# Decayed linear attention with group norm, then a top-4 expert layer

A Trainium2 kernel in raw Bass, and a series of changes to it. Each change is traced through the code, then its result is given.

The kernel handles two sequences of 1024 tokens in tiles of 128. It normalises and transposes the rows, projects them in eight steps per sequence with float32r high and low parts, scans the decayed products on the vector engine, projects the result with `wo`, and adds it to `x2`. A router then picks four of 64 experts per token, and sixteen groups of expert pairs run beside a shared expert. All eight PSUM banks are allocated once and reused under several names, such as `ps_t`, `ps_y` and `ps_l`. Each engine runs its own program, and counted semaphores such as `xlo_ready`, `rows_copied` and `x2_done` order the writers and readers of each bank and buffer.

## The inputs

The reference program's inputs, by name, type and shape:

~~~text
L0_attn_x: float32 [2, 1024, 512]
L0_attn_Wr: float32 [512, 512]
L0_attn_Wk: float32 [512, 512]
L0_attn_Wv: float32 [512, 512]
L0_attn_Wo: float32 [512, 512]
L0_attn_decay: float32 [512]
L0_attn_gn_weight: float32 [512]
L0_attn_gn_bias: float32 [512]
L0_ffn_w_router: float32 [64, 512]
L0_ffn_w_gate: float32 [64, 512, 384]
L0_ffn_w_up: float32 [64, 512, 384]
L0_ffn_w_down: float32 [64, 384, 512]
L0_ffn_w_sh_gate: float32 [512, 384]
L0_ffn_w_sh_up: float32 [512, 384]
L0_ffn_w_sh_down: float32 [384, 512]
~~~

## The kernel

This version passes the check below. Parts that the changes do not touch are left out, as marked.

~~~python
from contextlib import ExitStack
import concourse.bass as bass
from concourse import mybir
F32 = mybir.dt.float32
F32R = mybir.dt.float32r
U32 = mybir.dt.uint32
I32 = mybir.dt.int32
BF16 = mybir.dt.bfloat16
ALU = mybir.AluOpType
ACT = mybir.ActivationFunctionType
AX = mybir.AxisListType
P = 128
SEQS, T, D = 2, 1024, 512
TOKENS = SEQS * T
KC = D // P
TILES = T // P
HALF = 512
STEPS = KC * T // HALF
E, TOPK, I, C = 64, 4, 384, 64
IC = I // P
ROW = D + E
LN_EPS = 1e-5
SENTINEL, TAKEN = -3.0e38, -3.3e38
NORMS = 2 * TILES + 1
MEMBER = 4096.0
GROUPS = E // 4
W = KC * I
SLOTS = 3
PIECES = 1
FILL = 2 * PIECES * 16
ADD = 16
LEAD = 4
TAIL = 3
SHARED = TOKENS // P - LEAD
LATE = TOKENS // P - LEAD
def moe_block(nc, x, wr, wk, wv, wo, decay, gn_w, gn_b, w_router, w_gate, w_up, w_down,
              sh_gate, sh_up, sh_down, out):
    xw_dram = nc.dram_tensor("xw_dram", [TOKENS, ROW], F32, kind="Internal").ap()
    xt_dram = nc.dram_tensor("xt_dram", [TOKENS // P, P, D], F32, kind="Internal").ap()
    with ExitStack() as ctx:
        def sem(name):
            return ctx.enter_context(nc.semaphore(name))
        def sem2(name):
            return [sem(f"{name}{u}") for u in range(2)]
        bank = [ctx.enter_context(nc.psum_tensor(f"bank{i}", [P, 512], F32)) for i in range(8)]
        ps_r, ps_k, ps_v, ps_t = bank[0:2], bank[2:4], bank[4:6], bank[6:8]
        ps_y, ps_l, ps_mean = [ps_r[0], ps_v[0], ps_r[1], ps_v[1]], ps_k, ps_k[1]
        ps_g, ps_u, ps_xt, ps_ht, ps_d = bank[0:2], bank[2:4], bank[4], bank[5], bank[6:8]
        ps_tok = ps_ht[:, I:I + P]
        start = (nc.sbuf_base + 63) // 64 * 64
        top = [start]
        def room(size):
            at = top[0]
            top[0] += size
            return at
        def tile(name, shape, dt=F32, at=None):
            size = 4
            for n in shape[1:]:
                size *= n
            return nc.alloc_sbuf_tensor_at(name, shape, dt, offset=room((size + 31) // 32 * 32) if at is None else at)
        K4 = 4 * T
        ident = tile("ident", [P, P])
        ident_half = tile("ident_half", [P, P], BF16)
        mean_mat = tile("mean_mat", [P, P])
        ones = tile("ones", [P, 1])
        minus_half = tile("minus_half", [P, 1])
        dec = tile("dec", [P, 5, KC])
        gnw_sb, gnb_sb = tile("gnw_sb", [P, KC]), tile("gnb_sb", [P, KC])
        ramp_at = room(HALF * 4)
        ramp = tile("ramp", [P, HALF], at=ramp_at)
        router_sb = tile("router_sb", [P, KC, E])
        wo_at = room(2 * KC * D * 4)
        wo_hi, wo_lo = (tile(f"wo_{n}", [P, KC, D], F32R, at=wo_at + i * KC * D * 4) for i, n in enumerate(("hi", "lo")))
        row_w, row_b = tile("row_w", [P, D]), tile("row_b", [P, D])
        w_at = [room(2 * 3 * W * 4) for _ in range(2)]
        assert 3 * 2 * KC * P == 2 * W
        w_parts = tile("w_parts", [P, KC, 3, 2, KC, P], F32R, at=w_at[0])
        w_hi, w_lo = ([w_parts[:, :, i, side, :, :] for i in range(3)] for side in range(2))
        ring_at = w_at[0] + 16 * K4
        RING = 4
# ... lines 81 to 83 left out
        x_at = (xhi_at, w_at[0] + 12 * K4)
        x_hi, x_lo = ([tile(f"x_{part}{h}", [P, KC, HALF], F32R, at=x_at[h] + side * 2 * K4) for h in range(2)]
                      for side, part in enumerate(("hi", "lo")))
        scale_at, inv_at, out_at = room(4 * K4), room(4 * K4), room(8 * K4)
# ... lines 88 to 162 left out
        w_sb = [tile(f"w_sb{n}", [P, 3, 2, W], at=a) for n, a in enumerate(w_at)]
        xg = [[tile(f"xg{r}{u}", [P, ROW], at=wo_at + (2 * r + u) * ROW * 4) for u in range(2)] for r in range(2)]
        ctx.enter_context(nc.sbuf_tensor("arena", [P, (arena_end - nc.sbuf_base + 3) // 4], F32))
        def place(p, k):
            return p % (SLOTS + 1 if k < 2 else SLOTS)
        def uses(p, k):
            return p // (SLOTS + 1 if k < 2 else SLOTS)
        def matrix(p, e, k):
            return extra[k][e][:, :] if place(p, k) == SLOTS else w_sb[place(p, k)][:, k, e, :]
        def pair_bank(j, u):
            return ps_d[j == GROUPS - 1 and u == 1]
        def in_parts(j, u):
            return j + u <= SHARED
        def gate_up(p, e, k):
            return matrix(p, e, k).rearrange("p (c n) -> p c n", c=KC)
        def down(p, e):
            return matrix(p, e, 2).rearrange("p (c n) -> p c n", c=IC)
        sh_gu = [sh_sb[:, w, :].rearrange("p (c n) -> p c n", c=KC) for w in range(2)]
        sh_dn = sh_sb[:, 2, :].rearrange("p (c n) -> p c n", c=IC)
        def fill_matrix(eng, p, k, experts=range(2)):
            for e in experts:
                src = (w_gate, w_up, w_down)[k][p * 2 + e].rearrange("(p c) n -> p (c n)", p=P)
                for h in range(PIECES):
                    cols = slice(h * W // PIECES, (h + 1) * W // PIECES)
                    eng.dma_start(matrix(p, e, k)[:, cols], src[:, cols]).then_inc(w_full[k][place(p, k)], 16)
        def chunk(ap, c, n=KC):
            return ap.rearrange("p (m c) -> p c m", c=n)[:, c, :]
        BATCHES = range(3, SHARED + 1, 3)
        def landed(j, u):
            return (2 * j + 1 + u + sum(b < j + u for b in BATCHES)) * ADD
        def turned_stores(i):
            return 16 * len(range(i, LATE, 4))
        def need(eng, s, v):
            if v > 0:
                eng.wait_ge(s, v)
# ... lines 198 to 253 left out
        def xin_place(n):
            if n < TILES and n not in (4, 5):
                i = n % 6
                return ring[i], ring_full[i], 16 * (n // 6 + 1)
            if n < TILES:
                return xin[n % 2], xin_full[n % 2], 16
            i, u = divmod(n - TILES, 3)
            return xin[u], xin_full[u], 16 * (i + 1 + (u < 2))
        def xc_place(n):
            i = n % RING if n < TILES else (n - TILES) // 2
            before = 2 if i < 2 else 1
            return x2[n], ring_full[i], 16 * (before + (n // RING if n < TILES else TILES // RING) + 1)
        def tile_part(x, n):
            h, i = divmod(n % TILES, TILES // 2)
            return x[h][:, :, i * P:(i + 1) * P]
        def split(ap, k):
            return ap[:, k, :].rearrange("p (c m) -> p c m", m=P)
        def turned_after(s):
            return {0: (4,), 1: (5, 6), 2: (7,)}.get(s, ())
        class Steps:
            def __init__(self, eng, s):
                self.eng, self.s, self.base, self.n = eng, s, 0, 0
            def then(self, ins, apart=False):
                self.n += 1
                ins.then_inc(self.s, 1)
                self.eng.wait_ge(self.s, self.base + self.n)
                if apart:
                    self.eng.nop(nofuse=True)
        block = ctx.enter_context(nc.Block())
        @block.sync
        def _(sp):
            def load_x(n, place):
                dst, full, _ = place(n)
                sp.dma_start(dst[:, :], x[n * P:(n + 1) * P, :]).then_inc(full, 16)
            def load_matrix(p, k):
                if k < 2 and p > SLOTS:
                    sp.wait_ge((g_ready, u_ready)[k][p % 2], p // 2 - 1)
                fill_matrix(sp, p, k)
            def load_down(p):
                sp.wait_ge(d_ready[(p - SLOTS) % 2], (p - SLOTS) // 2 + 1)
                fill_matrix(sp, p, 2)
            def load_shared_tile(t):
                if t >= 2:
                    sp.wait_ge(u_ready[2], t + LEAD - 1)
                sp.dma_start(xS[t % 2][:, :, :].rearrange("p c t -> p (c t)"),
                             xt_dram[t]).then_inc(xS_full[t % 2], 16)
# ... lines 300 to 303 left out
            for i, w in enumerate((wr, wv, wk)):
                sp.dma_start(raw[i][:, :, :], w.rearrange("(p c) n -> p c n", c=KC)).then_inc(raw_in[i], 16)
            sp.dma_start(gnw_sb[:, :], gn_w.rearrange("(c p) -> p c", p=P), allow_slow_non_contiguous=True).then_inc(vectors_in, 16)
            sp.dma_start(gnb_sb[:, :], gn_b.rearrange("(c p) -> p c", p=P), allow_slow_non_contiguous=True).then_inc(vectors_in, 16)
            sp.dma_start(raw[3][:, :, :], wo.rearrange("(c p) n -> p c n", p=P)).then_inc(raw_in[3], 16)
            for n in range(4, 6):
                load_x(n, xin_place)
# ... lines 311 to 327 left out
            def load_second_rows(c):
                n = TILES + 2 * c
                sp.wait_ge(vscaled, STEPS + KC + c + 1)
                sp.dma_start(x2_second[:, 2 * c:2 * c + 2, :],
                             x[n * P:(n + 2) * P, :].rearrange("(a p) m -> p a m", p=P)).then_inc(xc_place(n)[1], 16)
# ... lines 333 to 375 left out
        def _(pool):
            seq = Steps(pool, pool_seq)
            pool.iota(pos_i[:, :], pattern=[[1, T]], base=0, channel_multiplier=0).then_inc(const_ready, 1)
            pool.memset(minus_half[:, :], -0.5)
            pool.memset(ident[:, :], 0.0).then_inc(ident_steps, 1)
            pool.wait_ge(ident_steps, 1)
            pool.affine_select(out=ident[:, :], in_=ident[:, :], compare_op=ALU.not_equal, fill=1.0,
                               base=0, pattern=[[-1, P]], channel_multiplier=1).then_inc(ident_steps, 1)
            norms = [0]
            def powers(count):
                for _ in range(count):
                    n = norms[0]
                    pool.wait_ge(var_ready, n + 1)
                    pool.tensor_tensor(rstd[n % 4][:, :], var_eps[n % 4][:, :], minus_half[:, :],
                                       ALU.pow).then_inc(rstd_ready, 1)
                    norms[0] += 1
            powers(1)
            pool.memset(mean_mat[:, :], 1.0 / P)
            pool.memset(ones[:, :], 1.0).then_inc(const_ready, 1)
            powers(3)
            for i in (0, 2):
                for c in range(KC):
                    if c == 0:
                        pool.wait_ge(hi_ready, i + 1)
                    ins = pool.tensor_tensor(w_lo[i][:, :, c, :], split(raw[i], c), w_hi[i][:, :, c, :].bitcast(F32), ALU.subtract)
                ins.then_inc(lo_ready, 1)
            powers(2)
            def scale_step(s):
                u, b, c = s % 2, s // STEPS, s % KC
                h = s % STEPS // KC
                t = slice(h * HALF, (h + 1) * HALF)
                pool.wait_ge(vcopy_done, s + 1)
                if b == 0:
# ... lines 409 to 412 left out
            def out_low(s):
                u, c, h = s % 2, s % KC, s % STEPS // KC
                t = slice(h * HALF, (h + 1) * HALF)
                pool.wait_ge(outhi_done, s + 1)
                pool.tensor_tensor(out_lo[:, c, t], r_sb[u][:, :], out_hi[:, c, t].bitcast(F32),
                                   ALU.subtract).then_inc(outlo_done, 1)
            def add_row(n):
                b = n // TILES
                _, full, value = xc_place(n)
                pool.wait_ge(row_ready, b + 1)
                pool.wait_ge(full, value)
                pool.tensor_tensor(x2[n][:, :], x2[n][:, :], row[:, :], ALU.add).then_inc(xrow_done, 1)
            def mask_weights(b):
                pool.wait_ge(exp_done, b + 1)
                pool.wait_ge(mask_ready, 2 * (b + 1))
                pool.tensor_tensor(wgt[:, :, :], wgt[:, :, :], mask[:, :, :], ALU.mult).then_inc(masked, 1)
            def scale_weights(b):
                pool.wait_ge(sums_ready, b + 1)
                pool.tensor_tensor(wgt[:, :, :], wgt[:, :, :], wsum[:, :, :].to_broadcast([P, TILES, E]),
                                   ALU.mult).then_inc(wgt_ready, 1)
# ... lines 433 to 440 left out
            def store_weights(b):
                pool.wait_ge(wgt_ready, b + 1)
                pool.dma_start(xw_dram[b * T:(b + 1) * T, D:ROW].rearrange("(i p) e -> p i e", p=P),
                               wgt[:, :, :]).then_inc(wgt_stored, 16)
            for s in range(STEPS):
# ... lines 446 to 448 left out
                if s == 1:
# ... lines 450 to 453 left out
                    pool.iota(ramp[:, :], pattern=[[-1, HALF]], base=TOKENS, channel_multiplier=0,
                              allow_small_or_imprecise_dtypes=True).then_inc(const_ready, 1)
                if s:
                    out_low(s - 1)
# ... lines 458 to 487 left out
            def gather(j, u):
                need(pool, xg_turned[u], j - 1)
                need(pool, wcol_ready[u], j - 1)
                pool.indirect_dma_start(out=xg[j % 2][u][:, :], out_offset=None, in_=xw_dram[:, :],
                                        in_offset=bass.IndirectOffsetOnAxis(ap=pair_idx[:, 2 * j + u:2 * j + u + 1], axis=0),
                                        ).then_inc(xg_full[j % 2][u], 16)
# ... lines 494 to 523 left out
            for j in range(GROUPS):
# ... lines 525 to 529 left out
                add_group(j)
            pool.wait_ge(added, landed(GROUPS - 1, 1))
        @block.scalar
        def _(act):
            def turned_x(n):
                bank_n = n % 2 if n < TILES else 1
                act.wait_ge(xn_turned, n + 1)
                if n == TILES:
                    act.wait_ge(k_ready, STEPS)
                act.activation(tile_part(x_hi, n), ps_t[bank_n][:, :].rearrange("p (c t) -> p c t", c=KC),
                               ACT.Copy).then_inc(xhi_ready, 1)
            def step(s):
                u = s % 2
# ... lines 543 to 552 left out
                if s == STEPS:
                    act.wait_ge(xw_turned, TILES)
                    for i in range(4):
                        act.wait_ge(xw_stored[i], 16 * TILES // 4)
                act.activation(v_sb[u][:, :], ps_v[u][:, :], ACT.Copy).then_inc(vcopy_done, 1)
            def out_high(s):
                u, c, h = s % 2, s % KC, s % STEPS // KC
                act.wait_ge(out_done, s + 1)
                if s == 0:
                    act.wait_ge(lo_ready, 2)
                    act.wait_ge(v_lo_ready, 1)
                if s == STEPS:
                    act.wait_ge(y_ready, TILES)
                act.activation(out_hi[:, c, h * HALF:(h + 1) * HALF], r_sb[u][:, :], ACT.Copy).then_inc(outhi_done, 1)
            def norm_x(n, m):
                u = (TILES + 2 + m) % 4
                act.wait_ge(shift_ready, 2 * (n - TILES))
                act.wait_ge(xn_turned, n - 1)
                act.activation(xn[n % 2][:, :], xin_place(n)[0][:, :], ACT.Identity, scale=rstd[u][:, :],
                               bias=shift[u][:, :]).then_inc(xn_ready, 1)
            def norm_xw(n):
                u = (TILES + 2 + 2 * n) % 4
                act.wait_ge(shift_ready, 2 * n + 1)
                if n >= 4:
                    act.wait_ge(xw_turned, n - 3)
                    act.wait_ge(xw_stored[n % 4], 16)
                act.activation(xw[n][:, :], x2[n][:, :], ACT.Identity, scale=rstd[u][:, :],
                               bias=shift[u][:, :]).then_inc(xw_ready, 1)
            def turned_xw(n):
# ... lines 582 to 591 left out
                act.activation(xwT[n][:, :, :], ps_t[n % 2 if b else 0][:, :].rearrange("p (c t) -> p c t", c=KC),
                               ACT.Copy).then_inc(xwT_ready, 1)
            def store_residual(n):
                act.wait_ge(x2_done, n + 1)
                act.dma_start(out[n * P:(n + 1) * P, :], x2[n][:, :]).then_inc(x2_stored[n % 4], 16)
            def store_normed(n):
                act.wait_ge(xw_ready, n + 1)
                act.dma_start(xw_dram[n * P:(n + 1) * P, 0:D], xw[n][:, :]).then_inc(xw_stored[n % 4], 16)
            def store_late(t):
                act.wait_ge(yS_ready, t + 1)
                act.dma_start(out[(LATE + t) * P:(LATE + t + 1) * P, :], x2[LATE + t][:, :]).then_inc(late_stored, 16)
            def store_turned(n):
                act.wait_ge(xwT_ready, n + 1)
                act.dma_start(xt_dram[n], xwT[n][:, :, :].rearrange("p c t -> p (c t)")).then_inc(xwT_stored[n % 4], 16)
            def take_logits(n):
                act.wait_ge(logit_ready, n + 1)
                if n == TILES:
                    act.wait_ge(mask_ready, 2)
                act.activation(logits[:, n % TILES, 0:E], ps_l[n % 2][:, 0:E], ACT.Copy).then_inc(logit_copied, 1)
            def exponentials(b):
                act.wait_ge(diff_ready, 2 * (b + 1))
                act.activation(wgt[:, :, :], wgt[:, :, :], ACT.Exp).then_inc(exp_done, 1)
            def output_weights():
                act.wait_ge(rows_ready, 1)
                act.activation(row_w[:, :], ps_v[1][:, :], ACT.Copy).then_inc(rows_copied, 1)
                act.wait_ge(rows_ready, 2)
                act.activation(row_b[:, :], ps_k[1][:, :], ACT.Copy).then_inc(rows_copied, 1)
                act.wait_ge(vectors_in, 16 * 2)
                act.wait_ge(raw_in[3], 16)
                for c in range(KC):
                    act.activation(wo_hi[:, c, :], raw[3][:, c, :], ACT.Copy, scale=gnw_sb[:, c:c + 1]).then_inc(wo_hi_ready, 1)
            act.dma_start(dec[:, 0, :], decay.rearrange("(c p) -> p c", p=P),
                          allow_slow_non_contiguous=True).then_inc(dec_in, 16)
            act.wait_ge(dec_in, 16)
            act.activation(dec[:, 1, :], dec[:, 0, :], ACT.Sigmoid).then_inc(setup, 1)
            def high(n):
                act.wait_ge(raw_in[n], 16)
                act.activation(w_hi[n], raw[n][:, :, :].rearrange("p k (c m) -> p c k m", m=P), ACT.Copy).then_inc(hi_ready, 1)
            for n in range(3):
                turned_x(n)
# ... lines 632 to 637 left out
            act.wait_ge(setup, 3)
            act.wait_ge(const_ready, 1)
            for c in range(KC):
                act.activation(scale[:, c, :], pos_i[:, :], ACT.Exp, scale=dec[:, 3, c:c + 1]).then_inc(setup, 1)
            for c in range(KC):
                act.wait_ge(power_ready, c + 1)
                act.activation(inv[:, c, :], inv[:, c, :], ACT.Exp).then_inc(inv_made, 1)
            for s in range(STEPS):
                step(s)
                if s == 0:
                    output_weights()
                else:
                    out_high(s - 1)
                for n in turned_after(s):
                    turned_x(n)
            out_high(STEPS - 1)
            turned_x(TILES)
            norm_x(TILES + 1, 1)
            norm_xw(0)
            for i in range(TILES):
                store_residual(i)
                store_normed(i)
                turned_xw(i)
                store_turned(i)
                if i + 1 < TILES:
                    turned_x(TILES + 1 + i)
                    norm_xw(i + 1)
                if i + 2 < TILES:
                    norm_x(TILES + 2 + i, 3 + 2 * i)
# ... lines 667 to 690 left out
            def turned_tokens(j, u):
                act.wait_ge(xg_turned[u], j + 1)
                need(act, u_ready[1 - u], j + u)
                act.activation(xT[:, :, :], ps_xt[:, :].rearrange("p (c t) -> p c t", c=KC),
                               ACT.Copy).then_inc(xT_ready[u], 1)
            def silu(j, u):
                act.wait_ge(g_ready[u], j + 1)
                need(act, gu_ready[1 - u], j + u)
                act.activation(sg[0][:, :], ps_g[0][:, 0:I], ACT.Silu).then_inc(sg_ready[u], 1)
            def silu_shared(t):
                act.wait_ge(g_ready[2], t + 1)
                need(act, gu_ready[2], t)
                act.activation(sg[1][:, :], ps_g[1][:, 0:I], ACT.Silu).then_inc(sg_ready[2], 1)
            def shared_out(t):
                act.wait_ge(d_ready[2], t + LEAD + 1)
                if t >= 3 and t % 3 == 0:
                    act.wait_ge(added, landed(t, 0) + ADD)
                act.activation(yS[:, t % 3, :], ps_d[1][:, :], ACT.Copy).then_inc(yS_ready, 1)
            def pair_out(j, u):
                act.wait_ge(d_ready[u], j + 1)
                need(act, m_ready[1 - u], j + u)
                act.wait_ge(wcol_ready[u], j + 1)
                y_to = (y if in_parts(j, u) else y_whole)[:, :]
                act.activation(y_to, pair_bank(j, u)[:, :], ACT.Copy, scale=wcol[j % 3][u][:, :]).then_inc(y_out[u], 1)
            def group(j):
                first, last, shared = j == 0, j == GROUPS - 1, j <= SHARED
# ... lines 717 to 734 left out
            def shared_turn_copy(t):
                act.wait_ge(gu_turned[2], t + 1)
                need(act, d_ready[2], t)
                act.activation(guT[1][:, :, :], ps_xt[:, 0:I].rearrange("p (c t) -> p c t", c=IC),
                               ACT.Copy).then_inc(guT_ready[2], 1)
            silu_shared(0)
            silu_shared(1)
# ... lines 742 to 753 left out
        def _(dve):
            seq = Steps(dve, dve_seq)
            norms = [0, 0]
            def give_variance(var):
                dve.tensor_scalar(var_eps[norms[0] % 4][:, :], var, LN_EPS, None, ALU.add).then_inc(var_ready, 1)
                norms[0] += 1
            def take_power():
                norms[1] += 1
                dve.wait_ge(rstd_ready, norms[1])
                return rstd[(norms[1] - 1) % 4]
# ... lines 764 to 771 left out
            def normalise(src, dst):
                u = norms[1] % 4
                r = take_power()
                return dve.tensor_scalar(dst[:, :], src[:, :], mv[u][:, 0:1], r[:, :], ALU.subtract, ALU.mult)
            def x_stats(n):
                x_tile, full, value = xin_place(n)
                dve.wait_ge(full, value)
                row_stats(x_tile, shifted=n > TILES)
            def x_norm(n):
                need(dve, xn_turned, n - 1)
                normalise(xin_place(n)[0], xn[n % 2]).then_inc(xn_ready, 1)
            def x_low(n):
# ... lines 784 to 787 left out
                dve.tensor_tensor(tile_part(x_lo, n), ps_t[bank_n][:, :].rearrange("p (c t) -> p c t", c=KC),
                                  tile_part(x_hi, n).bitcast(F32), ALU.subtract).then_inc(xlo_ready, 1)
            def invert(s):
                c, h = s % KC, s // KC
                t = slice(h * HALF, (h + 1) * HALF)
                dve.tensor_scalar(inv[:, c, t], inv[:, c, t], 1e10, None, ALU.min).then_inc(inv_ready, 1)
            def step(s):
                u, c, h = s % 2, s % KC, s % STEPS // KC
                dve.wait_ge(k_ready, s + 1)
                dve.wait_ge(vscaled, s + 1)
                dve.tensor_tensor(kv[:, :], ps_k[u][:, :], v_sb[u][:, :], ALU.mult).then_inc(kv_done, 1)
                dve.wait_ge(kv_done, s + 1)
                seq.then(dve.tensor_tensor_scan(state[u][:, :], ones[:, :].to_broadcast([P, HALF]), kv[:, :],
# ... lines 801 to 807 left out
            def partition_mean(b):
                dve.wait_ge(stat_done, (b + 1) * STEPS)
                dve.nop(nofuse=True)
                dve.bn_aggr(gmv[:, :], gstats[:, :, :].rearrange("p a b -> p (a b)")).then_inc(gpart_ready, 1)
# ... lines 812 to 818 left out
            def sequence_variance(b):
                dve.wait_ge(gmean_ready, 2 * b + 2)
                give_variance(ps_mean[:, 1:2])
            def sequence_row(b):
                seq.then(dve.tensor_copy(grstd[:, :], take_power()[:, :]))
                seq.then(dve.tensor_tensor(grow[:, :], gtmp[:, 0:1], grstd[:, :], ALU.mult))
                if b == 0:
                    dve.wait_ge(rows_copied, 2)
                seq.then(dve.tensor_scalar(row[:, :], row_w[:, :], grow[:, :], None, ALU.mult))
                dve.tensor_tensor(row[:, :], row_b[:, :], row[:, :], ALU.subtract).then_inc(row_ready, 1)
            def residual(n):
                dve.wait_ge(y_ready, n + 1)
                dve.wait_ge(xrow_done, n + 1)
                dve.scalar_tensor_tensor(out=x2[n][:, :], in0=ps_y[n % 4][:, :], scalar=grstd[:, :], in1=x2[n][:, :],
                                         op0=ALU.mult, op1=ALU.add).then_inc(x2_done, 1)
                dve.wait_ge(x2_done, n + 1)
                row_stats(x2[n], shifted=n < TILES)
            def second_norm(n):
                normalise(x2[n], xw[n]).then_inc(xw_ready, 1)
            def take_logits(n):
                dve.wait_ge(logit_ready, n + 1)
                dve.tensor_copy(logits[:, n % TILES, 0:E], ps_l[n % 2][:, 0:E]).then_inc(logit_copied, 1)
            def pick(b, h):
                tiles = slice(h * TILES // 2, (h + 1) * TILES // 2)
                dve.wait_ge(logit_copied, b * TILES + tiles.stop)
                for i in range(tiles.start, tiles.stop):
                    dve.max(top8[:, i, :], logits[:, i, 0:E]).then_inc(dve_seq, 1)
                    seq.n += 1
                dve.wait_ge(dve_seq, seq.n)
                seq.then(dve.tensor_copy(pick8[:, tiles, 0:TOPK], top8[:, tiles, 0:TOPK]))
                dve.wait_ge(xn_turned, 2 * TILES)
                need(dve, wgt_stored, 16 * b)
                dve.tensor_tensor(wgt[:, tiles, :], logits[:, tiles, 0:E],
                                  top8[:, tiles, 0:1].to_broadcast([P, TILES // 2, E]), ALU.subtract).then_inc(diff_ready, 1)
                dve.wait_ge(diff_ready, 2 * b + h + 1)
                for i in range(tiles.start, tiles.stop):
                    dve.match_replace(logits[:, i, :], pick8[:, i, :], logits[:, i, :], TAKEN).then_inc(dve_seq, 1)
                    seq.n += 1
                dve.wait_ge(dve_seq, seq.n)
                dve.tensor_scalar(mask[:, tiles, :], logits[:, tiles, 0:E], TAKEN, None, ALU.is_equal).then_inc(mask_ready, 1)
                seq.then(dve.memset(logits[:, tiles, E:], SENTINEL))
            def make_keys(b):
                dve.wait_ge(mask_turned, 2 * (b + 1))
                dve.scalar_tensor_tensor(out=key[:, 0:HALF], in0=ps_t[0][:, :], scalar=MEMBER, in1=ramp[:, :],
                                         op0=ALU.mult, op1=ALU.add).then_inc(keys_made, 1)
                dve.wait_ge(keys_made, b + 1)
            def best_rounds(b, rounds):
                keys = key[:, 0:HALF + b * C]
                for k in rounds:
                    found = best[:, 8 * k:8 * k + 8] if b else key[:, HALF + 8 * k:HALF + 8 * k + 8]
                    if b and k == C // 8 - 1:
                        dve.max(found, keys).then_inc(best_ready, 1)
                        dve.wait_ge(best_ready, 1)
# ... lines 872 to 875 left out
            def weight_sums(b):
                dve.wait_ge(masked, b + 1)
                seq.then(dve.tensor_reduce(wsum[:, :, 0], wgt[:, :, :], AX.X, ALU.add))
                dve.reciprocal(wsum[:, :, :], wsum[:, :, :]).then_inc(sums_ready, 1)
# ... lines 880 to 906 left out
            invert(0)
            dve.wait_ge(const_ready, 2)
            for s in range(STEPS):
                if s + 1 < STEPS:
                    invert(s + 1)
                if s in (1, 2):
                    for c in (2 * s - 2, 2 * s - 1):
                        dve.wait_ge(wo_hi_ready, c + 1)
                        dve.scalar_tensor_tensor(out=wo_lo[:, c, :], in0=raw[3][:, c, :], scalar=gnw_sb[:, c:c + 1],
                                                 in1=wo_hi[:, c, :].bitcast(F32), op0=ALU.mult,
                                                 op1=ALU.subtract).then_inc(wo_lo_ready, 1)
                step(s)
                for n in turned_after(s):
# ... lines 920 to 943 left out
            take_logits(TILES - 1)
            dve.wait_ge(const_ready, 3)
            seq.then(dve.tensor_scalar(ramp[E:P, :], ramp[E:P, :], -float(HALF), None, ALU.add))
            for s in range(STEPS, 2 * STEPS):
# ... lines 948 to 965 left out
            def gated(j, u):
                dve.wait_ge(sg_ready[u], j + 1)
                dve.wait_ge(u_ready[u], j + 1)
                need(dve, gu_turned[1 - u], j + u)
                dve.tensor_tensor(gu[0][:, :], sg[0][:, :], ps_u[0][:, 0:I], ALU.mult).then_inc(gu_ready[u], 1)
            def turn_copy(j, u):
                dve.wait_ge(gu_turned[u], j + 1)
                need(dve, d_ready[1 - u], j + u)
                dve.tensor_copy(guT[0][:, :, :], ps_ht[:, 0:I].rearrange("p (c t) -> p c t", c=IC)).then_inc(guT_ready[u], 1)
            def gated_shared(t):
                dve.wait_ge(sg_ready[2], t + 1)
                dve.wait_ge(u_ready[2], t + 1)
                need(dve, gu_turned[2], t)
                dve.tensor_tensor(gu[1][:, :], sg[1][:, :], ps_u[1][:, 0:I], ALU.mult).then_inc(gu_ready[2], 1)
            def turn_copy_shared(t):
                dve.wait_ge(gu_turned[2], t + 1)
                need(dve, d_ready[2], t)
                dve.tensor_copy(guT[1][:, :, :], ps_d[1][:, 0:I].rearrange("p (c t) -> p c t", c=IC)).then_inc(guT_ready[2], 1)
# ... lines 984 to 1010 left out
            def shared_residual(t):
                dve.wait_ge(d_ready[2], t + 1)
                dve.tensor_tensor(x2[LATE + t][:, :], ps_d[1][:, :], x2[LATE + t][:, :], ALU.add).then_inc(yS_ready, 1)
# ... lines 1014 to 1016 left out
            def merged_out(j, u):
                dve.wait_ge(m_ready[u], j + 1)
                if j:
                    dve.wait_ge(added, landed(j - 1, u))
                dve.tensor_copy(ym[u][:, :], pair_bank(j, u)[:, :]).then_inc(ym_ready[u], 1)
# ... lines 1022 to 1030 left out
            def low_part(j, u):
# ... lines 1032 to 1034 left out
                dve.scalar_tensor_tensor(out=y_low[:, :], in0=pair_bank(j, u)[:, :], scalar=wcol[j % 3][u][:, :],
                                         in1=y[:, :].bitcast(F32), op0=ALU.mult, op1=ALU.subtract).then_inc(ylow_ready[u], 1)
            def columns(j, u):
                k = j * 4 + D + 2 * u
# ... lines 1039 to 1043 left out
            def group(j):
# ... lines 1045 to 1068 left out
                same_tokens(j, 1)
            for j in range(GROUPS):
                group(j)
            merged_out(GROUPS - 1, 1)
        @block.tensor
        def _(pe):
            def turn_x(n):
                pe.wait_ge(xn_ready, n + 1)
                need(pe, xlo_ready, n - 1 if n < TILES else n)
                bank_n = n % 2 if n < TILES else 1
                for c in range(KC):
                    ins = pe.transpose(ps_t[bank_n][:, c * P:(c + 1) * P], chunk(xn[n % 2][:, :], c), ident[:, :])
                ins.then_inc(xn_turned, 1)
            def output_rows():
                pe.wait_ge(vectors_in, 16 * 2)
                pe.wait_ge(raw_in[3], 16)
                for ps, vector in ((ps_v[1], gnw_sb), (ps_k[1], gnb_sb)):
                    for c in range(KC):
                        ins = pe.matmul(ps[:, :], vector[:, c:c + 1].to_broadcast([P, P]), raw[3][:, c, :],
                                        start=(c == 0), stop=(c == KC - 1))
                    ins.then_inc(rows_ready, 1)
            def first_of_second(i, half):
                if half == 0:
                    pe.wait_ge(xlo_ready, TILES + TILES // 2)
                    pe.wait_ge(x2_done, KC + 1 + i)
                    need(pe, (sig_done, vcopy_done)[i], STEPS - 1)
                parts = []
                for k in range(KC):
                    hi, lo = w_hi[i][:, 0, k, :], w_lo[i][:, 0, k, :]
                    parts += [(hi, x_hi[0][:, k, :]), (hi, x_lo[0][:, k, :]), (lo, x_hi[0][:, k, :])]
                size = len(parts) // 2
                for n in range(half * size, (half + 1) * size):
                    w, xp = parts[n]
                    ins = pe.matmul((ps_r, ps_v)[i][0][:, :], w, xp, start=(n == 0), stop=(n == 2 * size - 1))
                if half:
                    ins.then_inc((r_ready, v_ready)[i], 1)
            def step(s):
# ... lines 1106 to 1108 left out
                if s == STEPS + 1:
                    pe.wait_ge(x2_done, TILES)
                    pe.wait_ge(logit_copied, TILES)
                if s % STEPS in (0, KC):
                    pe.wait_ge(xlo_ready, s // STEPS * TILES + (h + 1) * TILES // 2)
                for i, (ps, free, ready) in enumerate(((ps_r, sig_done, r_ready), (ps_v, vcopy_done, v_ready),
                                                       (ps_k, kv_done, k_ready))):
                    if s == STEPS and i < 2:
                        continue
                    if s == 0:
                        pe.wait_ge(hi_ready, i + 1)
                    need(pe, free, s - 1)
                    if s == 1 and i:
                        pe.wait_ge(rows_copied, i)
                    parts = []
                    for k in range(KC):
                        hi, lo = w_hi[i][:, c, k, :], w_lo[i][:, c, k, :]
                        parts += [(hi, x_hi[h][:, k, :]), (hi, x_lo[h][:, k, :]), (lo, x_hi[h][:, k, :])]
                    if s == 0:
                        parts = parts[0::3] + parts[1::3] + parts[2::3]
                    for n, (w, xp) in enumerate(parts):
                        if s == 0 and n == 2 * KC:
                            pe.wait_ge((lo_ready, v_lo_ready, lo_ready)[i], (1, 1, 2)[i])
                        ins = pe.matmul(ps[u][:, :], w, xp, start=(n == 0), stop=(n == len(parts) - 1))
                    ins.then_inc(ready, 1)
            def average(b, n):
                pe.wait_ge(gpart_ready, 2 * b + n + 1)
                pe.matmul(ps_mean[:, n:n + 1], mean_mat[:, :], gmv[:, 0:1] if n == 0 else gtmp[:, 2:3],
                          start=True, stop=True).then_inc(gmean_ready, 1)
            def project(n):
                i, b = n % TILES, n // TILES
                if i in (0, 4):
                    pe.wait_ge(outlo_done, b * STEPS + (KC if i == 0 else STEPS))
                if i < 4:
                    pe.wait_ge((sig_done, vcopy_done)[i % 2], (b + 1) * STEPS - 1 + i // 2)
                if i >= 4:
                    pe.wait_ge(x2_done, n - 3)
                parts = []
                for c in range(KC):
                    hi, lo = out_hi[:, c, i * P:(i + 1) * P], out_lo[:, c, i * P:(i + 1) * P]
                    parts += [(hi, wo_hi[:, c, :]), (hi, wo_lo[:, c, :]), (lo, wo_hi[:, c, :])]
                for m, (o, w) in enumerate(parts):
                    ins = pe.matmul(ps_y[n % 4][:, :], o, w, start=(m == 0), stop=(m == len(parts) - 1))
                ins.then_inc(y_ready, 1)
            def turn_xw(n):
                b = n // TILES
                bank_n = n % 2 if b else 0
                pe.wait_ge(xw_ready, n + 1)
                if n == 0:
                    pe.wait_ge(xlo_ready, TILES - 1)
                elif b and n < TILES + 2:
                    pe.wait_ge(keys_made, 1)
                else:
                    pe.wait_ge(xwT_ready, n - 1 if b else n)
                for c in range(KC):
                    ins = pe.transpose(ps_t[bank_n][:, c * P:(c + 1) * P], chunk(xw[n][:, :], c), ident[:, :])
                ins.then_inc(xw_turned, 1)
            def router(n):
                pe.wait_ge(xwT_ready, n + 1)
                if n % TILES < 2:
                    pe.wait_ge(kv_done, (n // TILES + 1) * STEPS)
                else:
                    pe.wait_ge(logit_copied, n - 1)
                for c in range(KC):
                    ins = pe.matmul(ps_l[n % 2][:, 0:E], xwT[n][:, c, :], router_sb[:, c, :],
                                    start=(c == 0), stop=(c == KC - 1))
                ins.then_inc(logit_ready, 1)
            def turn_masks(b, h):
                pe.wait_ge(const_ready, 3)
                pe.wait_ge(xlo_ready, 2 * TILES)
                pe.wait_ge(xwT_ready, (b + 1) * TILES)
                pe.wait_ge(mask_ready, 2 * b + h + 1)
                for i in range(TILES // 2):
                    ins = pe.matmul(ps_t[0][h * E:(h + 1) * E, i * P:(i + 1) * P], mask[:, h * (TILES // 2) + i, :],
                                    ident_half[:, :], start=True, stop=True)
                ins.then_inc(mask_turned, 1)
            def move_best():
                pe.wait_ge(best_ready, 1)
                pe.matmul(ps_u[0][0:E, 0:C], ident[:, E:P], best[:, :], start=True, stop=True).then_inc(best_moved, 1)
            pe.wait_ge(ident_steps, 2)
            for n in range(4):
                turn_x(n)
            for s in range(STEPS):
                step(s)
                if s == 0:
                    output_rows()
                for n in turned_after(s):
                    turn_x(n)
            pe.wait_ge(wo_lo_ready, KC)
            pe.wait_ge(const_ready, 2)
            def first_projections(b):
                project(b * TILES)
                project(b * TILES + 1)
                average(b, 0)
                average(b, 1)
                if b == 0:
                    turn_x(TILES)
                project(b * TILES + 2)
                project(b * TILES + 3)
            first_projections(0)
            pe.wait_ge(router_in, 16)
            for i in range(TILES):
                if i + 4 < TILES:
                    project(i + 4)
                if i:
                    router(i - 1)
                if i >= KC:
# ... lines 1216 to 1241 left out
            def shared_product(t, w):
# ... lines 1243 to 1248 left out
                ins.then_inc(ready, 1)
            def turn_shared(t, ps):
                pe.wait_ge(gu_ready[2], t + 1)
                if t < TAIL:
# ... lines 1253 to 1291 left out
            def turn_tokens_of_pair(j, u):
                pe.wait_ge(tok_col_ready[u], j + 1)
                pe.wait_ge(guT_ready[u], j + 1)
                pe.matmul(ps_tok[:, :], tok_col[u][:, :].to_broadcast([P, P]), ident[:, :],
                          start=True, stop=True).then_inc(tok_row_ready[u], 1)
# ... lines 1297 to 1306 left out
            def weights_in(p, k):
                pe.wait_ge(w_full[k][place(p, k)], FILL * (uses(p, k) + 1))
# ... lines 1309 to 1372 left out
_ARGS = ["L0_attn_x", "L0_attn_Wr", "L0_attn_Wk", "L0_attn_Wv", "L0_attn_Wo", "L0_attn_decay", "L0_attn_gn_weight",
         "L0_attn_gn_bias", "L0_ffn_w_router", "L0_ffn_w_gate", "L0_ffn_w_up", "L0_ffn_w_down",
         "L0_ffn_w_sh_gate", "L0_ffn_w_sh_up", "L0_ffn_w_sh_down"]
_SWAPPED = {"L0_attn_Wr", "L0_attn_Wk", "L0_attn_Wv", "L0_attn_Wo", "L0_ffn_w_router"}
def kernel(**inputs):
# ... lines 1378 to 1383 left out
    for name in _ARGS:
# ... lines 1385 to 1391 left out
        args.append(nc.dram_tensor(f"in_{name}", a.shape, _mybir.dt.from_np(a.dtype), kind="ExternalInput").ap())
    shape = inputs["L0_attn_x"].shape
    out = nc.dram_tensor("out_dram", (shape[0] * shape[1], shape[2]), F32, kind="ExternalOutput").ap()
# ... lines 1395 to 1398 left out
~~~

## The check

Each version is built for the chip and then run in the instruction-level simulator with its race detector on. The run must end, and the outputs must be finite and agree with the reference within bounds. A version can fail by a data race (a PSUM bank conflict among them), a semaphore race, a deadlock, NaN or inf, wrong values, a read of memory that it has not written, or a refusal by the build. The simulator fills memory that was never written with NaN and refuses most reads of bytes that still belong to an earlier tile.

## Change 1, to the kernel above

~~~diff
--- before.py
+++ after.py
@@ -63,6 +63,7 @@
         ident_half = tile("ident_half", [P, P], BF16)
         mean_mat = tile("mean_mat", [P, P])
         ones = tile("ones", [P, 1])
+        ones_r = tile("ones_r", [P, 1], F32R)
         minus_half = tile("minus_half", [P, 1])
         dec = tile("dec", [P, 5, KC])
         gnw_sb, gnb_sb = tile("gnw_sb", [P, KC]), tile("gnb_sb", [P, KC])
@@ -268,6 +269,9 @@
             return x[h][:, :, i * P:(i + 1) * P]
         def split(ap, k):
             return ap[:, k, :].rearrange("p (c m) -> p c m", m=P)
+        def picked(b, h):
+            cut = (TILES // 2, 3 * TILES // 4)[b]
+            return slice(h * cut, TILES if h else cut)
         def turned_after(s):
             return {0: (4,), 1: (5, 6), 2: (7,)}.get(s, ())
         class Steps:
@@ -392,6 +396,8 @@
             powers(1)
             pool.memset(mean_mat[:, :], 1.0 / P)
             pool.memset(ones[:, :], 1.0).then_inc(const_ready, 1)
+            pool.wait_ge(const_ready, 2)
+            pool.tensor_copy(ones_r[:, :], ones[:, :])
             powers(3)
             for i in (0, 2):
                 for c in range(KC):
@@ -613,8 +619,6 @@
                 act.activation(wgt[:, :, :], wgt[:, :, :], ACT.Exp).then_inc(exp_done, 1)
             def output_weights():
                 act.wait_ge(rows_ready, 1)
-                act.activation(row_w[:, :], ps_v[1][:, :], ACT.Copy).then_inc(rows_copied, 1)
-                act.wait_ge(rows_ready, 2)
                 act.activation(row_b[:, :], ps_k[1][:, :], ACT.Copy).then_inc(rows_copied, 1)
                 act.wait_ge(vectors_in, 16 * 2)
                 act.wait_ge(raw_in[3], 16)
@@ -839,7 +843,7 @@
                 dve.wait_ge(logit_ready, n + 1)
                 dve.tensor_copy(logits[:, n % TILES, 0:E], ps_l[n % 2][:, 0:E]).then_inc(logit_copied, 1)
             def pick(b, h):
-                tiles = slice(h * TILES // 2, (h + 1) * TILES // 2)
+                tiles = picked(b, h)
                 dve.wait_ge(logit_copied, b * TILES + tiles.stop)
                 for i in range(tiles.start, tiles.stop):
                     dve.max(top8[:, i, :], logits[:, i, 0:E]).then_inc(dve_seq, 1)
@@ -849,7 +853,7 @@
                 dve.wait_ge(xn_turned, 2 * TILES)
                 need(dve, wgt_stored, 16 * b)
                 dve.tensor_tensor(wgt[:, tiles, :], logits[:, tiles, 0:E],
-                                  top8[:, tiles, 0:1].to_broadcast([P, TILES // 2, E]), ALU.subtract).then_inc(diff_ready, 1)
+                                  top8[:, tiles, 0:1].to_broadcast([P, tiles.stop - tiles.start, E]), ALU.subtract).then_inc(diff_ready, 1)
                 dve.wait_ge(diff_ready, 2 * b + h + 1)
                 for i in range(tiles.start, tiles.stop):
                     dve.match_replace(logits[:, i, :], pick8[:, i, :], logits[:, i, :], TAKEN).then_inc(dve_seq, 1)
@@ -1082,11 +1086,18 @@
             def output_rows():
                 pe.wait_ge(vectors_in, 16 * 2)
                 pe.wait_ge(raw_in[3], 16)
-                for ps, vector in ((ps_v[1], gnw_sb), (ps_k[1], gnb_sb)):
-                    for c in range(KC):
-                        ins = pe.matmul(ps[:, :], vector[:, c:c + 1].to_broadcast([P, P]), raw[3][:, c, :],
-                                        start=(c == 0), stop=(c == KC - 1))
-                    ins.then_inc(rows_ready, 1)
+                for c in range(KC):
+                    ins = pe.matmul(ps_k[1][:, :], gnb_sb[:, c:c + 1].to_broadcast([P, P]), raw[3][:, c, :],
+                                    start=(c == 0), stop=(c == KC - 1))
+                ins.then_inc(rows_ready, 1)
+            def output_row_w():
+                pe.wait_ge(xlo_ready, TILES)
+                pe.wait_ge(const_ready, 3)
+                for c in range(KC):
+                    for part in (wo_hi, wo_lo):
+                        ins = pe.matmul(ps_t[0][:, :], ones_r[:, :].to_broadcast([P, P]), part[:, c, :],
+                                        start=(c == 0 and part is wo_hi), stop=(c == KC - 1 and part is wo_lo))
+                ins.then_inc(rows_ready, 1)
             def first_of_second(i, half):
                 if half == 0:
                     pe.wait_ge(xlo_ready, TILES + TILES // 2)
@@ -1118,8 +1129,8 @@
                     if s == 0:
                         pe.wait_ge(hi_ready, i + 1)
                     need(pe, free, s - 1)
-                    if s == 1 and i:
-                        pe.wait_ge(rows_copied, i)
+                    if s == 1 and i == 2:
+                        pe.wait_ge(rows_copied, 1)
                     parts = []
                     for k in range(KC):
                         hi, lo = w_hi[i][:, c, k, :], w_lo[i][:, c, k, :]
@@ -1155,7 +1166,7 @@
                 bank_n = n % 2 if b else 0
                 pe.wait_ge(xw_ready, n + 1)
                 if n == 0:
-                    pe.wait_ge(xlo_ready, TILES - 1)
+                    pe.wait_ge(rows_copied, 2)
                 elif b and n < TILES + 2:
                     pe.wait_ge(keys_made, 1)
                 else:
@@ -1178,8 +1189,9 @@
                 pe.wait_ge(xlo_ready, 2 * TILES)
                 pe.wait_ge(xwT_ready, (b + 1) * TILES)
                 pe.wait_ge(mask_ready, 2 * b + h + 1)
-                for i in range(TILES // 2):
-                    ins = pe.matmul(ps_t[0][h * E:(h + 1) * E, i * P:(i + 1) * P], mask[:, h * (TILES // 2) + i, :],
+                for n in range(picked(b, h).start, picked(b, h).stop):
+                    half, i = divmod(n, TILES // 2)
+                    ins = pe.matmul(ps_t[0][half * E:(half + 1) * E, i * P:(i + 1) * P], mask[:, n, :],
                                     ident_half[:, :], start=True, stop=True)
                 ins.then_inc(mask_turned, 1)
             def move_best():
@@ -1200,6 +1212,8 @@
                 project(b * TILES)
                 project(b * TILES + 1)
                 average(b, 0)
+                if b == 0:
+                    output_row_w()
                 average(b, 1)
                 if b == 0:
                     turn_x(TILES)
~~~

The change computes the weight row late in `output_row_w` from `ones_r`, `wo_hi` and `wo_lo`, drops a copy from `output_weights`, and splits the second sequence's tiles unevenly through `picked`. Two things are to be checked: whether `mask_turned` still stands for every tile that `make_keys` reads, and whether `row_w` is written and `rows_copied` reaches 2 for `turn_xw` and `sequence_row`.

`TILES` is 8, so `picked(1, 0)` is tiles 0 to 5 and `picked(1, 1)` is tiles 6 and 7. `turn_masks` walks the same slices, and `divmod(n, TILES // 2)` gives the eight tiles eight separate blocks of `ps_t[0]`. Each call adds one to `mask_turned` on its last matmul. Matmuls complete in program order, as the Trainium skill's "TensorE: Matmul & The Clock Gate" states, so the 4 that `make_keys(1)` awaits covers every tile.

`output_weights`, called once at `s == 0`, keeps the `row_b` copy, which brings `rows_copied` to 1. The diff deletes the `row_w` copy together with its increment, while `output_row_w` leaves the row in `ps_t[0]`. `sequence_row(0)` stops at `dve.wait_ge(rows_copied, 2)`, so `row_ready` stays 0. `add_row(0)` then never raises `xrow_done`, and `residual(0)` never raises `x2_done`. At `project(4)` the tensor engine waits for `x2_done` to reach 1 and stays there.

The unwritten `row_w` is a second fault, but its read in `sequence_row` lies behind the wait that never passes.

Verdict: it deadlocks.

Result: the version deadlocked.

~~~text
DeadlockException: Deadlock detected!
simulate(): machine quiescent with 31 timeline(s) still parked — deadlock:
  core 0 I-1426: parked on SemWait { wait: SyncWait { sync_type: semaphore, id: 129, ant_name: Some("shift_ready"), wait_mode: sem_ge_imm, wait_value: Some(2), wait_reg: None }, receive_overhead_ns: 4 }
  core 0 I-2362: parked on SemWait { wait: SyncWait { sync_type: semaphore, id: 119, ant_name: Some("rows_copied"), wait_mode: sem_ge_imm, wait_value: Some(2), wait_reg: None }, receive_overhead_ns: 7 }
  core 0 I-2364: parked on DeviceAcquire { device: Engine { engine: DVE, component: WAIT_STAGE }, role: OTHER, parts: DeviceParts { mask: 65535, mode: 0 } }
  core 0 I-2366: parked on DeviceAcquire { device: Engine { engine: DVE, component: WAIT_STAGE }, role: OTHER, parts: DeviceParts { mask: 65535, mode: 0 } }
[cut]
~~~

## Change 2, to the kernel above

~~~diff
--- before.py
+++ after.py
@@ -1155,7 +1155,7 @@
                 bank_n = n % 2 if b else 0
                 pe.wait_ge(xw_ready, n + 1)
                 if n == 0:
-                    pe.wait_ge(xlo_ready, TILES - 1)
+                    pe.wait_ge(rows_copied, 2)
                 elif b and n < TILES + 2:
                     pe.wait_ge(keys_made, 1)
                 else:
~~~

The change makes the first `turn_xw` wait for `rows_copied` to reach 2 instead of for `xlo_ready` to reach `TILES - 1`. Two things are to be checked: whether every earlier read of `ps_t[0]` by `turned_x` and `x_low` is finished when `turn_xw(0)` writes that bank, and whether `rows_copied` reaches 2 without needing anything the tensor engine issues after that wait.

`turn_xw(0)` writes `ps_t[0]`, where `turn_x` earlier put the even tiles 0, 2, 4 and 6; `turn_x(TILES)` uses bank 1. `x_low(6)` reads that bank together with the `x_hi` tile that `turned_x(6)` makes from it, then adds one to `xlo_ready`. The tensor engine's printed program runs from `pe.wait_ge(ident_steps, 2)` through `first_projections(0)` without a `turn_xw`. Inside it, `turn_x(8)` runs `need(pe, xlo_ready, n - 1 if n < TILES else n)`, a wait for 8. `x_low(8)` reads what `turn_x(8)` writes, so the eight increments belong to tiles 0 to 7. Both readers are finished, and the removed wait for 7 was already covered.

`rows_copied` is raised twice in `output_weights`, at `s == 0`, after `rows_ready` 1 and 2 from `output_rows`. The tensor engine issues `output_rows` at its own `s == 0`. In `step(1)` it already runs `if s == 1 and i:` with `pe.wait_ge(rows_copied, i)`, which reaches 2 at `i == 2`. The new wait comes later on the same engine and is met when it is reached.

Verdict: it passes the check.

Result: the version passed the check.

## Change 3, on top of change 2

~~~diff
--- before.py
+++ after.py
@@ -63,6 +63,7 @@
         ident_half = tile("ident_half", [P, P], BF16)
         mean_mat = tile("mean_mat", [P, P])
         ones = tile("ones", [P, 1])
+        ones_r = tile("ones_r", [P, 1], F32R)
         minus_half = tile("minus_half", [P, 1])
         dec = tile("dec", [P, 5, KC])
         gnw_sb, gnb_sb = tile("gnw_sb", [P, KC]), tile("gnb_sb", [P, KC])
@@ -268,6 +269,9 @@
             return x[h][:, :, i * P:(i + 1) * P]
         def split(ap, k):
             return ap[:, k, :].rearrange("p (c m) -> p c m", m=P)
+        def picked(b, h):
+            cut = (TILES // 2, 3 * TILES // 4)[b]
+            return slice(h * cut, TILES if h else cut)
         def turned_after(s):
             return {0: (4,), 1: (5, 6), 2: (7,)}.get(s, ())
         class Steps:
@@ -392,6 +396,8 @@
             powers(1)
             pool.memset(mean_mat[:, :], 1.0 / P)
             pool.memset(ones[:, :], 1.0).then_inc(const_ready, 1)
+            pool.wait_ge(const_ready, 2)
+            pool.tensor_copy(ones_r[:, :], ones[:, :])
             powers(3)
             for i in (0, 2):
                 for c in range(KC):
@@ -613,8 +619,6 @@
                 act.activation(wgt[:, :, :], wgt[:, :, :], ACT.Exp).then_inc(exp_done, 1)
             def output_weights():
                 act.wait_ge(rows_ready, 1)
-                act.activation(row_w[:, :], ps_v[1][:, :], ACT.Copy).then_inc(rows_copied, 1)
-                act.wait_ge(rows_ready, 2)
                 act.activation(row_b[:, :], ps_k[1][:, :], ACT.Copy).then_inc(rows_copied, 1)
                 act.wait_ge(vectors_in, 16 * 2)
                 act.wait_ge(raw_in[3], 16)
@@ -651,6 +655,8 @@
                 for n in turned_after(s):
                     turned_x(n)
             out_high(STEPS - 1)
+            act.wait_ge(rows_ready, 2)
+            act.activation(row_w[:, :], ps_t[0][:, :], ACT.Copy).then_inc(rows_copied, 1)
             turned_x(TILES)
             norm_x(TILES + 1, 1)
             norm_xw(0)
@@ -839,7 +845,7 @@
                 dve.wait_ge(logit_ready, n + 1)
                 dve.tensor_copy(logits[:, n % TILES, 0:E], ps_l[n % 2][:, 0:E]).then_inc(logit_copied, 1)
             def pick(b, h):
-                tiles = slice(h * TILES // 2, (h + 1) * TILES // 2)
+                tiles = picked(b, h)
                 dve.wait_ge(logit_copied, b * TILES + tiles.stop)
                 for i in range(tiles.start, tiles.stop):
                     dve.max(top8[:, i, :], logits[:, i, 0:E]).then_inc(dve_seq, 1)
@@ -849,7 +855,7 @@
                 dve.wait_ge(xn_turned, 2 * TILES)
                 need(dve, wgt_stored, 16 * b)
                 dve.tensor_tensor(wgt[:, tiles, :], logits[:, tiles, 0:E],
-                                  top8[:, tiles, 0:1].to_broadcast([P, TILES // 2, E]), ALU.subtract).then_inc(diff_ready, 1)
+                                  top8[:, tiles, 0:1].to_broadcast([P, tiles.stop - tiles.start, E]), ALU.subtract).then_inc(diff_ready, 1)
                 dve.wait_ge(diff_ready, 2 * b + h + 1)
                 for i in range(tiles.start, tiles.stop):
                     dve.match_replace(logits[:, i, :], pick8[:, i, :], logits[:, i, :], TAKEN).then_inc(dve_seq, 1)
@@ -1082,11 +1088,18 @@
             def output_rows():
                 pe.wait_ge(vectors_in, 16 * 2)
                 pe.wait_ge(raw_in[3], 16)
-                for ps, vector in ((ps_v[1], gnw_sb), (ps_k[1], gnb_sb)):
-                    for c in range(KC):
-                        ins = pe.matmul(ps[:, :], vector[:, c:c + 1].to_broadcast([P, P]), raw[3][:, c, :],
-                                        start=(c == 0), stop=(c == KC - 1))
-                    ins.then_inc(rows_ready, 1)
+                for c in range(KC):
+                    ins = pe.matmul(ps_k[1][:, :], gnb_sb[:, c:c + 1].to_broadcast([P, P]), raw[3][:, c, :],
+                                    start=(c == 0), stop=(c == KC - 1))
+                ins.then_inc(rows_ready, 1)
+            def output_row_w():
+                pe.wait_ge(xlo_ready, TILES)
+                pe.wait_ge(const_ready, 3)
+                for c in range(KC):
+                    for part in (wo_hi, wo_lo):
+                        ins = pe.matmul(ps_t[0][:, :], ones_r[:, :].to_broadcast([P, P]), part[:, c, :],
+                                        start=(c == 0 and part is wo_hi), stop=(c == KC - 1 and part is wo_lo))
+                ins.then_inc(rows_ready, 1)
             def first_of_second(i, half):
                 if half == 0:
                     pe.wait_ge(xlo_ready, TILES + TILES // 2)
@@ -1118,8 +1131,8 @@
                     if s == 0:
                         pe.wait_ge(hi_ready, i + 1)
                     need(pe, free, s - 1)
-                    if s == 1 and i:
-                        pe.wait_ge(rows_copied, i)
+                    if s == 1 and i == 2:
+                        pe.wait_ge(rows_copied, 1)
                     parts = []
                     for k in range(KC):
                         hi, lo = w_hi[i][:, c, k, :], w_lo[i][:, c, k, :]
@@ -1178,8 +1191,9 @@
                 pe.wait_ge(xlo_ready, 2 * TILES)
                 pe.wait_ge(xwT_ready, (b + 1) * TILES)
                 pe.wait_ge(mask_ready, 2 * b + h + 1)
-                for i in range(TILES // 2):
-                    ins = pe.matmul(ps_t[0][h * E:(h + 1) * E, i * P:(i + 1) * P], mask[:, h * (TILES // 2) + i, :],
+                for n in range(picked(b, h).start, picked(b, h).stop):
+                    half, i = divmod(n, TILES // 2)
+                    ins = pe.matmul(ps_t[0][half * E:(half + 1) * E, i * P:(i + 1) * P], mask[:, n, :],
                                     ident_half[:, :], start=True, stop=True)
                 ins.then_inc(mask_turned, 1)
             def move_best():
@@ -1200,6 +1214,8 @@
                 project(b * TILES)
                 project(b * TILES + 1)
                 average(b, 0)
+                if b == 0:
+                    output_row_w()
                 average(b, 1)
                 if b == 0:
                     turn_x(TILES)
~~~

The change computes the weight row late in `output_row_w` through `ps_t[0]`, copies it to `row_w` after the first sequence's last `out_high`, and splits the second sequence's tiles unevenly through `picked`. Two things are to be checked: whether `ones_r` is written before `output_row_w` reads it, and whether `ps_t[0]` keeps the row from `output_row_w` until the copy to `row_w` has read it.

The Pool's `iota` of `pos_i` and `memset` of `ones` bring `const_ready` to 2, and `pool.wait_ge(const_ready, 2)` holds the copy into `ones_r` until both are complete. The third increment is on the `iota` of `ramp` at `s == 1`, later in Pool order. By the Trainium skill's "GPSIMD Engine Reference", each core finishes its share of one instruction before starting the next, and completion needs all eight cores. So `pe.wait_ge(const_ready, 3)` in `output_row_w` implies that `ones_r` is written.

The eight matmuls of `output_row_w` form one group in `ps_t[0]`, begun after `xlo_ready` 8, and the last raises `rows_ready` to 2. ACT waits for that 2, copies the bank, and raises `rows_copied` from 1, left by `row_b`, to 2. Meanwhile `average(0, 1)` writes `ps_k[1]`, `turn_x(TILES)` writes `ps_t[1]`, and `project` writes `ps_r` and `ps_v`. `turn_xw(0)` waits for `rows_copied` 2, so the row stays. ACT's next call, `turned_x(TILES)`, needs a transpose issued after `output_row_w`, so the new wait asks for something earlier.

Verdict: it passes the check.

Result: the version passed the check.

## Change 4, on top of change 3

~~~diff
--- before.py
+++ after.py
@@ -270,7 +270,7 @@
         def split(ap, k):
             return ap[:, k, :].rearrange("p (c m) -> p c m", m=P)
         def picked(b, h):
-            cut = (TILES // 2, 3 * TILES // 4)[b]
+            cut = (TILES // 2, TILES // 2 + 1)[b]
             return slice(h * cut, TILES if h else cut)
         def turned_after(s):
             return {0: (4,), 1: (5, 6), 2: (7,)}.get(s, ())
@@ -396,8 +396,6 @@
             powers(1)
             pool.memset(mean_mat[:, :], 1.0 / P)
             pool.memset(ones[:, :], 1.0).then_inc(const_ready, 1)
-            pool.wait_ge(const_ready, 2)
-            pool.tensor_copy(ones_r[:, :], ones[:, :])
             powers(3)
             for i in (0, 2):
                 for c in range(KC):
@@ -619,6 +617,8 @@
                 act.activation(wgt[:, :, :], wgt[:, :, :], ACT.Exp).then_inc(exp_done, 1)
             def output_weights():
                 act.wait_ge(rows_ready, 1)
+                act.activation(row_w[:, :], ps_v[1][:, :], ACT.Copy).then_inc(rows_copied, 1)
+                act.wait_ge(rows_ready, 2)
                 act.activation(row_b[:, :], ps_k[1][:, :], ACT.Copy).then_inc(rows_copied, 1)
                 act.wait_ge(vectors_in, 16 * 2)
                 act.wait_ge(raw_in[3], 16)
~~~

The change moves the second sequence's cut in `picked` to `TILES // 2 + 1`, removes the `tensor_copy` into `ones_r`, and puts a `row_w` copy and a second `rows_ready` wait into `output_weights`. Two things are to be checked: whether `ones_r` holds written values when `output_row_w` reads it, and whether `rows_ready` can reach 2 while `output_weights` waits for it.

`pool.tensor_copy(ones_r[:, :], ones[:, :])` is removed, while `output_row_w` still takes `ones_r` as an operand, so that read has lost its write. It lies behind the tensor engine's eight `step` calls.

`output_rows` fills only `ps_k[1]` and brings `rows_ready` to 1. The second increment is in `output_row_w`, also after the eight steps. ACT would wait for it in `output_weights` with `vcopy_done` at 1, while `step(3)` on the tensor engine needs `vcopy_done` 2. So `rows_ready` could not reach 2.

A third place is met before either. One line above that wait, `rows_ready` 1 releases `act.activation(row_w[:, :], ps_v[1][:, :], ACT.Copy)`. That increment stands for `ps_k[1]` alone. `ps_v[1]` is `bank[5]`, and `step(0)` fills `ps_v[0]`. After `output_rows` the tensor engine has `turn_x(4)` and twelve matmuls of `step(1)` into `ps_r[1]` ahead of its first matmul into `ps_v[1]`. The copy therefore reads a bank that was never written, and the simulator refuses it.

Verdict: it reads memory that it has not written, or goes out of bounds.

Result: the version read memory that it had not written, or went out of bounds.

~~~text
RuntimeError: Attempt to read data for psum tensor bank5 (id: 6) accessed memory that's uninitialized
~~~

## Change 5, on top of change 3

~~~diff
--- before.py
+++ after.py
@@ -270,7 +270,7 @@
         def split(ap, k):
             return ap[:, k, :].rearrange("p (c m) -> p c m", m=P)
         def picked(b, h):
-            cut = (TILES // 2, 3 * TILES // 4)[b]
+            cut = (TILES // 2, TILES // 2 + 1)[b]
             return slice(h * cut, TILES if h else cut)
         def turned_after(s):
             return {0: (4,), 1: (5, 6), 2: (7,)}.get(s, ())
~~~

The change moves the second sequence's cut in `picked` from `3 * TILES // 4` to `TILES // 2 + 1`. Two things are to be checked: whether `pick` and `turn_masks` together handle each tile exactly once, with each `mask` tile written before it is read, and whether the `logit_copied` wait in `pick` covers every tile of the new slice and can be met where `pick` is called.

With `TILES` at 8 the cut is 5, so `picked(1, 0)` is tiles 0 to 4 and `picked(1, 1)` tiles 5 to 7, for `pick` and `turn_masks` alike. `pick` writes `mask` and raises `mask_ready` to 3, then 4, the values `turn_masks` awaits. `divmod(n, TILES // 2)` gives each tile its own block of `ps_t[0]`. `start=True` in the second call clears status bits and no data, by the Trainium skill's "PSUM — Partial Sum Buffer", so tile 4 survives. The old masks are free: `turn_xw(8)` waited for `keys_made` 1 and hence `mask_turned` 2, and `need(dve, wgt_stored, 16 * b)` in `pick` stands behind the Pool's read of `mask`, since `store_weights` follows `wgt_ready`, `sums_ready` and `masked`.

`take_logits` adds one to `logit_copied` per tile, and `pick(1, 0)` waits for 8 + 5 = 13. ACT's branch `if n == TILES` waits for `mask_ready` 2, so the first eight increments are the first sequence's, and, if ACT takes the tiles after that, as the branch suggests, its strict FIFO queue makes the next five tiles 0 to 4. The count passes 13 on its way to the 14 awaited at this call in the version it starts from. `pick(1, 1)` still waits for 16.

Verdict: it passes the check.

Result: the version passed the check.

## Change 6, on top of change 3

~~~diff
--- before.py
+++ after.py
@@ -1168,7 +1168,7 @@
                 bank_n = n % 2 if b else 0
                 pe.wait_ge(xw_ready, n + 1)
                 if n == 0:
-                    pe.wait_ge(rows_copied, 2)
+                    pe.wait_ge(xlo_ready, TILES - 1)
                 elif b and n < TILES + 2:
                     pe.wait_ge(keys_made, 1)
                 else:
~~~

The change makes the first `turn_xw` wait for `xlo_ready` to reach `TILES - 1` instead of for `rows_copied` to reach 2. Two things are to be checked: whether the copy of `ps_t[0]` into `row_w` is finished whenever `turn_xw(0)` may write that bank, and whether `sequence_row` reads `row_w` and `row_b` only after both copies have landed.

ACT copies `ps_t[0]` into `row_w` and so raises `rows_copied` to 2. On the tensor engine `project(4)` is issued at `i == 0` of the loop, and the printed program up to that call holds no `turn_xw`. `project(4)` waits for `x2_done` 1, which `residual(0)` gives after `xrow_done` 1. `add_row(0)` gives that after `row_ready` 1, which comes from the last instruction of `sequence_row(0)`, behind `dve.wait_ge(rows_copied, 2)`. The copy is therefore finished before the tensor engine passes `project(4)` and reaches `turn_xw(0)`. The wait for `xlo_ready` 7 is met already, since `output_row_w` waited for 8.

`rows_copied` has two increments. The `row_b` copy in `output_weights` follows `rows_ready` 1, and the `row_w` copy after `out_high(STEPS - 1)` follows `rows_ready` 2. Each increment is attached to its copy and fires when that copy completes. `sequence_row(0)` waits for 2 ahead of the `tensor_scalar` that reads `row_w` and the `tensor_tensor` that reads `row_b`, so both rows have landed. `sequence_row(1)` runs later on the same engine, behind that wait.

Verdict: it passes the check.

Result: the version passed the check.
